# Reworked end of the attention loop: the last six tiles go through the second norm and the router in pairs, with the closing steps of every engine written out by hand

A Trainium2 kernel in raw Bass, reviewed for correctness before it was run.

## The reference

~~~python
import numpy as np
import jax
import jax.numpy as jnp
def _softmax(x, axis=-1):
    return jax.nn.softmax(x, axis=axis)
def _gelu(x):
    return jax.nn.gelu(x, approximate=True)
def _silu(x):
    return jax.nn.silu(x)
def _sigmoid(x):
    return jax.nn.sigmoid(x)
def _layernorm(x, axis=-1, eps=1e-05):
    m = jnp.mean(x, axis=axis, keepdims=True)
    v = jnp.var(x, axis=axis, keepdims=True)
    return (x - m) / jnp.sqrt(v + eps)
def _scatter_add(tgt, idx, src, axis=0):
    return tgt.at[idx].add(src)
def _segment_sum(src, seg, n):
    return jax.ops.segment_sum(src, seg, n)
kernel_name = 'mk_vit_tower_d1_tok_img768_r4_a660a4'
def setup_inputs(seed: int=0):
    np.random.seed(seed)
    _w = jnp.asarray
    def _rec_inputs():
        import jax
        import jax.numpy as jnp
        _rk = jax.random.key(seed)
        x = -0.00016672 + 0.999947 * jax.random.normal(jax.random.fold_in(_rk, 1), (64, 3, 96, 96), jnp.float32)
        return x
    x = _rec_inputs()
    def _L0_tok_setup():
        import jax, jax.numpy as jnp
        import numpy as np
        P = 16
        EMBED_DIM = 192
        key = jax.random.key(seed)
        k1, k2 = jax.random.split(key)
        x = jax.random.normal(k1, (64, 3, 96, 96), dtype=jnp.float32)
        W = jax.random.normal(k2, (3 * P * P, EMBED_DIM), dtype=jnp.float32) * (1.0 / np.sqrt(3 * P * P))
        return {'x': x, 'W': W}
    _L0_tok_all = _L0_tok_setup()
    _L0_tok_in = {k: v for k, v in _L0_tok_all.items() if k in ('W',)}
    del _L0_tok_all
    def _L0_attn_setup():
        import jax, jax.numpy as jnp
        import numpy as np
        import math
        N_EMBED = 192
        N_HEAD = 12
        BLOCK_SIZE = 512
        B, T = (4, 512)
        key = jax.random.key(seed)
        ks = jax.random.split(key, 5)
        x = jax.random.normal(ks[0], (B, T, N_EMBED), dtype=jnp.float32)
        s = 1.0 / math.sqrt(N_EMBED)
        W_attn = jax.random.uniform(ks[1], (3 * N_EMBED, N_EMBED), minval=-s, maxval=s, dtype=jnp.float32)
        b_attn = jax.random.uniform(ks[2], (3 * N_EMBED,), minval=-s, maxval=s, dtype=jnp.float32)
        W_o = jax.random.uniform(ks[3], (N_EMBED, N_EMBED), minval=-s, maxval=s, dtype=jnp.float32)
        b_o = jax.random.uniform(ks[4], (N_EMBED,), minval=-s, maxval=s, dtype=jnp.float32)
        return {'x': x, 'W_attn': W_attn, 'b_attn': b_attn, 'W_o': W_o, 'b_o': b_o}
    _L0_attn_all = _L0_attn_setup()
    _L0_attn_in = {k: v for k, v in _L0_attn_all.items() if k in ('W_attn', 'b_attn', 'W_o', 'b_o')}
    del _L0_attn_all
    def _L0_ffn_setup():
        import jax, jax.numpy as jnp
        import numpy as np
        E, C, F, K = (8, 192, 768, 2)
        key = jax.random.key(seed)
        k0, k1, k2, k3 = jax.random.split(key, 4)
        B, T = (8, 512)
        return {'x': jax.random.normal(k0, (B, T, C), jnp.float32), 'router_w': jax.random.normal(k1, (E, C), jnp.float32) * 0.02, 'w1': jax.random.normal(k2, (E, C, F), jnp.float32) * 0.02, 'b1': jnp.zeros((E, F), jnp.float32), 'w2': jax.random.normal(k3, (E, F, C), jnp.float32) * 0.02, 'b2': jnp.zeros((E, C), jnp.float32)}
    _L0_ffn_all = _L0_ffn_setup()
    _L0_ffn_in = {k: v for k, v in _L0_ffn_all.items() if k in ('router_w', 'w1', 'b1', 'w2', 'b2')}
    del _L0_ffn_all
    return {'x': x, 'L0_tok_W': _L0_tok_in['W'], 'L0_attn_W_attn': _L0_attn_in['W_attn'], 'L0_attn_b_attn': _L0_attn_in['b_attn'], 'L0_attn_W_o': _L0_attn_in['W_o'], 'L0_attn_b_o': _L0_attn_in['b_o'], 'L0_ffn_router_w': _L0_ffn_in['router_w'], 'L0_ffn_w1': _L0_ffn_in['w1'], 'L0_ffn_b1': _L0_ffn_in['b1'], 'L0_ffn_w2': _L0_ffn_in['w2'], 'L0_ffn_b2': _L0_ffn_in['b2']}
def reference(x, L0_tok_W, L0_attn_W_attn, L0_attn_b_attn, L0_attn_W_o, L0_attn_b_o, L0_ffn_router_w, L0_ffn_w1, L0_ffn_b1, L0_ffn_w2, L0_ffn_b2):
    import jax
    import jax.numpy as jnp
    def _L0_tok_ref(x, W):
        import jax, jax.numpy as jnp
        import numpy as np
        P = 16
        EMBED_DIM = 192
        B, C, H, Wd = x.shape
        xp = x.reshape(B, C, H // P, P, Wd // P, P)
        xp = jnp.transpose(xp, (0, 2, 4, 3, 5, 1))
        xp = xp.reshape(B, H // P * (Wd // P), P * P * C)
        return jnp.einsum('bnd,de->bne', xp, W)
    def _L0_attn_ref(x, W_attn, b_attn, W_o, b_o):
        import jax, jax.numpy as jnp
        import numpy as np
        import math
        N_EMBED = 192
        N_HEAD = 12
        BLOCK_SIZE = 512
        B, T = (4, 512)
        Bsz, Tlen, C = x.shape
        hd = C // N_HEAD
        qkv = x @ W_attn.T + b_attn
        q, k, v = jnp.split(qkv, 3, axis=2)
        q = q.reshape(Bsz, Tlen, N_HEAD, hd).transpose(0, 2, 1, 3)
        k = k.reshape(Bsz, Tlen, N_HEAD, hd).transpose(0, 2, 1, 3)
        v = v.reshape(Bsz, Tlen, N_HEAD, hd).transpose(0, 2, 1, 3)
        att = jnp.einsum('bhqd,bhkd->bhqk', q, k) * (1.0 / math.sqrt(hd))
        causal = jnp.tril(jnp.ones((Tlen, Tlen), dtype=bool))
        att = jnp.where(causal[None, None], att, -jnp.inf)
        att = jax.nn.softmax(att, axis=-1)
        y = jnp.einsum('bhqk,bhkd->bhqd', att, v)
        y = y.transpose(0, 2, 1, 3).reshape(Bsz, Tlen, C)
        return y @ W_o.T + b_o
    def _L0_ffn_ref(x, router_w, w1, b1, w2, b2):
        import jax, jax.numpy as jnp
        import numpy as np
        E, C, F, K = (8, 192, 768, 2)
        B, T, Cc = x.shape
        flat = x.reshape(-1, Cc)
        logits = flat @ router_w.T
        probs = jax.nn.softmax(logits.astype(jnp.float32), axis=-1)
        top_w, top_i = jax.lax.top_k(probs, K)
        top_w = (top_w / top_w.sum(-1, keepdims=True)).astype(x.dtype)
        out = jnp.zeros_like(flat)
        for e in range(E):
            w_e = jnp.sum(top_w * (top_i == e), axis=-1)[:, None]
            h = jax.nn.gelu(flat @ w1[e] + b1[e], approximate=False)
            out = out + w_e * (h @ w2[e] + b2[e])
        return out.reshape(B, T, Cc)
    h = _L0_tok_ref(x, L0_tok_W)
    h = h + _L0_attn_ref(_layernorm(h, axis=-1), L0_attn_W_attn, L0_attn_b_attn, L0_attn_W_o, L0_attn_b_o)
    h = h + _L0_ffn_ref(_layernorm(h, axis=-1), L0_ffn_router_w, L0_ffn_w1, L0_ffn_b1, L0_ffn_w2, L0_ffn_b2)
    return h
_drawn_inputs = setup_inputs
def setup_inputs(seed=0):
    import zlib
    import numpy as np
    out = dict(_drawn_inputs(seed))
    spreads = {'L0_ffn_b1': (0.0, 0.374), 'L0_ffn_b2': (0.0, 0.1)}
    factors = {}
    for name, (base, spread) in spreads.items():
        noise = np.random.default_rng([zlib.crc32(name.encode()), seed]).standard_normal(out[name].shape)
        drawn = base * np.exp(spread * noise) if base else spread * noise
        out[name] = jnp.asarray(drawn.astype(out[name].dtype))
    for name, factor in factors.items():
        out[name] = (out[name] * factor).astype(out[name].dtype)
    return out
~~~

## The kernel before

This version passed the check below.

Parts that the change does not touch are left out, as marked.

~~~python
from contextlib import ExitStack
import numpy as np
import concourse.bass as bass
from concourse import mybir
F32 = mybir.dt.float32
F16 = mybir.dt.float16
BF16 = mybir.dt.bfloat16
U32 = mybir.dt.uint32
ALU = mybir.AluOpType
ACT = mybir.ActivationFunctionType
AX = mybir.AxisListType
B, CIN, IMG, PATCH = 64, 3, 96, 16
SIDE = IMG // PATCH
T = SIDE * SIDE
C, HEADS = 192, 12
HD = C // HEADS
E, F = 8, 768
DTOK = CIN * PATCH * PATCH
KT = DTOK // 128
TI = 3
TT = TI * T
NT = -(-B // TI)
HC = C // 2
HCP = 112
CA, CB = 128, C - 128
CX = CB + 2
HH = HEADS // 2
GH = 3
NG = HEADS // GH
KEYS = GH * T
GC = GH * HD
VD = HD + 1
VG = NG * VD
WQKV = 2 * C + GH * VG
FC = F // 128
LAST = B * T - (NT - 1) * TT
TOPK = 2
ST_ = 128
NS = TOPK * B * T // ST_ + E - 1
GAP, SECOND, ROW = C, C + 1, C + 2
SPARE = NS * ST_
HALF = NT // 2
BLANK = HALF * TT
S_X, S_W = 2.0 ** 8, 2.0 ** 10
S_XW = S_X * S_W
S_Q, S_V, S_P, S_G = 2.0 ** 6, 2.0 ** 8, 2.0 ** 12, 2.0 ** 6
EPS = 1e-5
PRODUCTS = [(0, 0), (0, 1), (1, 0)]
LAST_COLUMN = 2 * 127
LOW_A = C + CB
BLOCKS = (0, LOW_A, CA)
HIGH_A, LOWER_A, BOTH_B, HIGH_B_ONES = range(4)
UP_PRODUCTS = [(0, 0, HIGH_A), (0, 0, LOWER_A), (1, 0, HIGH_A), (0, 1, BOTH_B), (1, 1, HIGH_B_ONES)]
ROUTER_PRODUCTS = UP_PRODUCTS[:4] + [(1, 1, BOTH_B)]
AHEAD = 3
XBUF = 3
WTOK_PIECES = 3
FETCHED = 7
# ... lines 59 to 61 left out
def build(nc, xt, wtok, wqkv, wo, wr, b1, w1, w2, idf, idh, selq, causal, kmask, eid,
# ... lines 63 to 65 left out
    with ctx:
        def sb(name, shape, dt=F32):
            return ctx.enter_context(nc.sbuf_tensor(name, shape, dt))
        def sem(name):
            return ctx.enter_context(nc.semaphore(name))
        HS = sb("H", [128, NT * C])
        H = HS[0:TT, :]
        XRING, VRING, XSLOTS, WSLOTS = 4, 4, 8, 3
        XN = sb("XN", [HC + 1, XRING * 4 * TT], F16)
# ... lines 75 to 78 left out
        ST = sb("ST", [TT, 2 * NT * 6])
        MEAN, VAR, DM, LNV, HV, RS = [sb(n, [TT, 2 * NT]) for n in ("MEAN", "VAR", "DM", "LNV", "HV", "RS")]
        SCALE = sb("SCALE", [128, 1])
        EPSV = sb("EPSV", [TT, 1])
        ONE = sb("ONE", [2, 128], F16)
        IDF = sb("IDF", [128, 128])
        IDH = sb("IDH", [128, 128], F16)
        SELQ = sb("SELQ", [T, 128], BF16)
        CAUS = sb("CAUS", [T, T], BF16)
        KM = sb("KM", [HC, 2])
        EID = sb("EID", [TT, E])
        WA = [sb(f"WA{p}", [HC + 1, 2 * WQKV], F16) for p in "hl"]
        WO = [sb(f"WO{p}", [HC + 1, 2 * C], F16) for p in "hl"]
        WR = [sb(f"WR{p}", [128, 2 * E], F16) for p in "hl"]
        WSTG = sb("WSTG", [128, WSLOTS * F])
        XW = KT * TT
        REG = sb("REG", [128, max((4 + XBUF) * XW, NT * ROW)])
        XHL = REG[:, 4 * XW:(4 + XBUF) * XW].bitcast(F16)
        XS = [REG[:, n * XW:(n + 1) * XW] for n in range(4)]
        XS += [W1[1][:, 2 * (E * F - n * XW):2 * (E * F - (n - 1) * XW)].bitcast(F32) for n in range(XSLOTS - 4, 0, -1)]
        RB = REG[0:TT, 0:NT * ROW]
        RBH = RB.bitcast(F16)
        KROW = 2 * 2 * TT
        KBR = sb("KBR", [128, 1500])
        KB = KBR[0:HC, 0:2 * KROW]
        WT = [W2[0][:, E * W2E - (2 - p) * KT * C:E * W2E - (1 - p) * KT * C] for p in range(2)]
# ... lines 105 to 108 left out
        YO = [after(C) for _ in range(2)]
        BEFORE = after(64).bitcast(F16)[0:TT]
        ONES = after(64).bitcast(F16)[0:TT]
        IOTA = after(64).bitcast(F16)[0:TT]
        TILENO, CODE, SPAREROW, REAL = after(NS), after(TOPK * NT)[0:TT], after(NS), after(1)[0:TT]
        EXPF, EXPI = after(NS), after(NS).bitcast(mybir.dt.int32)
        CNTI = after(E).bitcast(mybir.dt.int32)
        CUM = [after(2 * E) for _ in range(2)]
        START = after(E)
        ISFIRST, UPPER, UNUSED, TWICE, GATE = [after(NS) for _ in range(5)]
        SOURCE, TARGET = [after(NS).bitcast(U32) for _ in range(2)]
        JUNK2 = after(1)[0:1]
        UNITY = after(1)[0:TT]
        DW = TI * (TT + T)
        PTR = sb("PTR", [128, 2 * NG * DW])
        PT = [PTR[0:KEYS, p * NG * DW:(p + 1) * NG * DW].bitcast(F16) for p in range(2)]
        SMALL = [(wtok, WT, 128, KT * C), (wqkv, WA, HC + 1, 2 * WQKV), (wo, WO, HC + 1, 2 * C), (wr, WR, 128, 2 * E),
# ... lines 126 to 132 left out
        G = PTR[:, 0:2 * F]
        GP = [PTR[:, (2 + p) * F:(3 + p) * F].bitcast(F16) for p in range(2)]
        XRS = 4
        XR = [REG[:, 6 * 2 * C + n * ROW:6 * 2 * C + (n + 1) * ROW] for n in range(XRS)]
# ... lines 137 to 141 left out
        XF = [sb(f"XF{n}", [TT, 2 * C]) for n in (1, 2)]
        XP = sb("XP", [TT, 2 * 2 * C], F16)
        QM = sb("QM", [HC, 2 * 2 * DW])
        VP = sb("VP", [TT, VRING * GH * 2 * VG], F16)
        VB = sb("VB", [KEYS, VRING * TI * GH * 2 * VG], F16)
        LG = sb("LG", [TT, NT * E])
        MX = sb("MX", [TT, 2 * HEADS])
        PR = sb("PR", [TT, 2 * HEADS * T])
        RD = sb("RD", [TT, 2 * HEADS])
        YF = sb("YF", [TT, 2 * C])
        YT = sb("YT", [128, 2 * 4 * ST_], F16)
        XT = sb("XT", [128, 2 * 3 * TT], F16)
        OH = WSTG[0:TT, 0:TOPK * NT * E]
        OWN = WSTG[0:TT, TOPK * NT * E:2 * TOPK * NT * E]
        SLOTS = WSTG[0:TT, 4 * NT * E:5 * NT * E]
        CHOSEN = WSTG[0:TT, 5 * NT * E:5 * NT * E + NT * E // 2].bitcast(F16)
        SAME, REST = PR[:, 0:NT * E], PR[:, NT * E:2 * NT * E]
        PASSED = WSTG[:, 6 * NT * E:6 * NT * E + NS * (E - 1)]
        RT = PR[:, 2 * NT * E:2 * NT * E + 8 * NT]
        SLOTF, HIGH, LOW, SLOTI, BITS = [PR[:, 2 * NT * E + (8 + 2 * n) * NT:2 * NT * E + (10 + 2 * n) * NT] for n in range(5)]
        SLOTI, BITS = SLOTI.bitcast(U32), BITS.bitcast(U32)
        HSTEP = NS + 1
        APART = VP[:, 0:TOPK * NT * ST_ // 4]
        AT_LOW = PTR[0:TT, 0:TOPK * NT * ST_ // 2].bitcast(F16)
        AT_HIGH = VB[0:TT, 0:TOPK * NT * HSTEP]
        PSA = ctx.enter_context(nc.psum_tensor("PSA", [128, 8 * 512], F32))
        def bank(n, rows, cols, dt=F32):
            v = PSA[0:rows, n * 512:(n + 1) * 512]
            return (v.bitcast(dt) if dt != F32 else v)[:, 0:cols]
# ... lines 171 to 174 left out
        wtok_hi, wtok_lo = sem("wtok_hi"), sem("wtok_lo")
        x_in = [sem(f"x_in{n}") for n in range(XSLOTS)]
        xh_done, xl_done, emb_mm, h_done = [sem(n) for n in ("xh_done", "xl_done", "emb_mm", "h_done")]
        st_done, st2_done, mv_done, ln_done, rs_done = [sem(n) for n in ("st_done", "st2_done", "mv_done", "ln_done", "rs_done")]
        n1_row, n1_hi, n1_lo, n1_mm, n1_done = [sem(f"norm1_{n}") for n in ("row", "hi", "lo", "mm", "done")]
        n2_row, n2_hi, n2_lo, n2_mm, n2_done = [sem(f"norm2_{n}") for n in ("row", "hi", "lo", "mm", "done")]
        qk_mm, v_mm = sem("qk_mm"), sem("v_mm")
        qh_done, kh_done, vh_done, vl_done = sem("qh_done"), sem("kh_done"), sem("vh_done"), sem("vl_done")
        v_in = [sem(f"v_in{n}") for n in range(2)]
        s_mm, mx_done, sub_done, p_done = sem("s_mm"), sem("mx_done"), sem("sub_done"), sem("p_done")
        pt_mm, pth_done, ptl_done = sem("pt_mm"), sem("pth_done"), sem("ptl_done")
        o_mm, rd_done, yf_done = sem("o_mm"), sem("rd_done"), sem("yf_done")
        yt_mm, yth_done, ytl_done, op_mm, h2_done = [sem(n) for n in ("yt_mm", "yth_done", "ytl_done", "op_mm", "h2_done")]
# ... lines 188 to 201 left out
        CONSTS = [(IDF, idf), (IDH, idh), (SELQ, selq), (CAUS, causal), (KM, kmask), (EID, eid)]
        LATER = [(REAL, real), (BEFORE, before), (TILENO, tileno), (IOTA, iota), (CODE, codes), (SPAREROW, spare)]
        CHOICE, GATES, COUNTED = 14, 18, 17
        FILLS = 10
        V_IN = 16 * TI * GH
        RELOADS = 6
# ... lines 208 to 210 left out
        def wtok_piece(ap, n):
            cols = KT * C // WTOK_PIECES
            return ap[:, n * cols:(n + 1) * cols]
        def htile(t):
            return H[:, ds(t * C, C)]
        def xn(t, p, c):
# ... lines 217 to 235 left out
        def heads(ap):
            return ap.rearrange("p (r h k) -> p r h k", r=3, h=4)
        def two(buf, t, cols):
            return buf[:, t % 2 * cols:(t % 2 + 1) * cols]
        def y_transposed():
            return bank(7, HC, 4 * TT)[:, 2 * TT:].rearrange("p (n q) -> p n q", q=TT)
        def y_part(t, low):
            return two(YT[0:HC, :], t, 4 * ST_).rearrange("p (n q) -> p n q", q=ST_)[:, 2 * low:2 * low + 2, 0:TT]
        def rows2(t, at, cols):
            return RBH[:, t * 2 * ROW + at:t * 2 * ROW + at + cols]
        PIECES = 2 * E
        PROJ, ROUT = 208, 448
        def piece(n):
            e, half = n % PIECES, W2E // 2
            slot = n % WSLOTS * F
            if n < PIECES:
                return W1, e * F, WSTG[:, slot:slot + F]
            return W2, e * half, WSTG[:, slot:slot + half]
        def pieces(i):
            return range(max(0, 3 * i // 2), min(2 * PIECES, 3 * (i + 1) // 2))
        FIRST_NORM, GROUP, DRAIN = 8, 4, 3
        SMALL_AT, CONSTS_AT = {6: 1, 7: 2, 8: 3, 9: 4}, 10
        EMBEDDED = {11: -6, 13: -5, 15: -4, 17: -3, 19: -2, 21: -1}
        def has(t):
            return 0 <= t < NT
        def norm2_at(i):
            at = {t: t + 5 for t in range(NT)}
            at.update({t: NT - 1 + (t - (NT - 6)) // 2 for t in range(NT - 6, NT)})
            return [t for t in range(NT) if at[t] == i]
        def norm2_upto(i):
            return sum(len(norm2_at(j - 1)) for j in range(i + 1))
        def group_end(t):
            return has(t) and (t % GROUP == GROUP - 1 or t == NT - 1)
        def group(t):
            return 2 + t // GROUP
        NORMS = [(0, FIRST_NORM), (FIRST_NORM, NT)]
# ... lines 272 to 276 left out
        PARTS = [(a, a + TOPK * NT // 4) for a in range(0, TOPK * NT, TOPK * NT // 4)]
        def at_low(a, b):
            return AT_LOW.rearrange("p (n c) -> p n c", c=ST_)[:, a:b, :]
        def at_high(a, b):
            return AT_HIGH.rearrange("p (n c) -> p n c", c=HSTEP)[:, a:b, 0:NS]
        def upto(t):
            return max(0, min(t, NT))
        @block.sync
        def _(sp):
            def patches(t):
                sp.dma_start(XS[t % XSLOTS], xt[t]).then_inc(x_in[t % XSLOTS], 16)
            def values_in(t):
                need(sp, vl_done, t + 2)
                need(sp, o_mm, t - 2)
# ... lines 291 to 323 left out
            for t in range(XSLOTS, NT):
                sp.wait_ge(xl_done, t - XSLOTS + 1)
                patches(t)
            for n in range(WSLOTS):
                weights(n)
            sp.wait_ge(consts_set, FILLS)
            for i in range(-2, NT + 1):
                for n in pieces(i - 1):
                    if n + WSLOTS < 2 * PIECES:
                        weights(n + WSLOTS)
                if has(i + 2) and i % 2 == 0:
                    values_in(i + 2)
            def residual_out(a, b):
                sp.wait_ge(n2_row, b)
                sp.dma_start(hrows.rearrange("(t p) c -> p t c", p=TT)[:, a:b, :],
                             H[:, a * C:b * C].rearrange("p (t c) -> p t c", c=C)).then_inc(h_stored, 16)
            residual_out(0, 16)
            sp.wait_ge(s_mm, NT)
            for dst, src in LATER:
                sp.dma_start(dst, src).then_inc(later_in, 16)
            sp.dma_start(xrows[BLANK:BLANK + 1, :], blank).then_inc(rows_stored, 16)
            sp.wait_ge(w_lo, 2 * PIECES)
            for p in range(2):
                sp.dma_start(up_biases(p), B1[p][:, :]).then_inc(bias_in, 16)
            sp.dma_start(down_biases(0, 1), down_biases(1, 0)).then_inc(bias_in, 16)
            residual_out(16, NT)
            sp.wait_ge(n2_lo, 2 * NT)
            sp.wait_ge(route, GATES)
            for n in range(2):
                first = n * (BLANK + 1)
                part = xrows[first:first + BLANK, :].rearrange("(t p) c -> p t c", p=TT)
                for a, b in ((0, 96), (96, TT)):
                    sp.dma_start(part[a:b], RB[a:b].rearrange("p (t c) -> p t c", c=ROW)[:, n * HALF:(n + 1) * HALF]).then_inc(rows_stored, 16)
            sp.wait_ge(h_stored, 16 * 2)
            for n in range(RELOADS):
# ... lines 359 to 366 left out
            for n, (at, tokens, home) in enumerate(BATCHES):
                sp.wait_ge(summed, 2 * n + 2)
                sp.dma_start(out.rearrange("(p j) c -> p (j c)", p=128)[:, at * C:(at + tokens) * C],
                             HS[:, at * C:(at + tokens) * C]).then_inc(out_stored, 16)
            sp.wait_ge(out_stored, 16 * len(BATCHES))
        @block.gpsimd
        def _(gp):
# ... lines 374 to 378 left out
            for n, (dst, value) in enumerate(fills):
                need(gp, consts_set, n)
                nc.gpsimd.memset(dst, value).then_inc(consts_set, 1)
            def norm1_row(t):
                need(gp, rs_done, 1 if t < FIRST_NORM else 2)
                need(gp, n1_lo, t - 1)
                nc.gpsimd.tensor_scalar(two(XF[0], t, C), htile(t), MEAN[:, t:t + 1], RS[:, t:t + 1],
                                        ALU.subtract, ALU.mult).then_inc(n1_row, 1)
            def norm1_low(t):
                need(gp, n1_hi, t + 1)
                xp = two(XP, t, 2 * C)
                nc.gpsimd.tensor_tensor(xp[:, C:2 * C], two(XF[0], t, C), xp[:, 0:C], ALU.subtract).then_inc(n1_lo, 1)
            def norm2_row(t):
                need(gp, rs_done, group(t) + 1)
                need(gp, n2_lo, 2 * t - 2)
                nc.gpsimd.tensor_scalar(two(XF[1], t, C), htile(t), MEAN[:, NT + t:NT + t + 1], RS[:, NT + t:NT + t + 1],
                                        ALU.subtract, ALU.mult).then_inc(n2_row, 1)
            def norm2_low(t):
                need(gp, n2_hi, t + 1)
                x = two(XF[1], t, C)
                nc.gpsimd.tensor_tensor(rows2(t, C, CB), x[:, CA:C], rows2(t, CA, CB), ALU.subtract).then_inc(n2_lo, 1)
                nc.gpsimd.tensor_tensor(rows2(t, LOW_A, CA), x[:, 0:CA], rows2(t, 0, CA), ALU.subtract).then_inc(n2_lo, 1)
            for i in range(-6, NT + DRAIN):
                if has(i + 5):
                    norm1_low(i + 5)
                for t in norm2_at(i - 1):
                    norm2_low(t)
                if has(i + 6):
                    norm1_row(i + 6)
                for t in norm2_at(i):
                    norm2_row(t)
            gp.wait_ge(s_mm, NT)
            nc.gpsimd.memset(ONES, 1.0).then_inc(ones_set, 1)
            gp.wait_ge(ones_set, 1)
            nc.gpsimd.memset(CUM[0], 0.0).then_inc(ones_set, 1)
            gp.wait_ge(ones_set, 2)
            nc.gpsimd.memset(CUM[1], 0.0).then_inc(ones_set, 1)
            gp.wait_ge(ones_set, 3)
            nc.gpsimd.memset(UNITY, 1.0).then_inc(ones_set, 1)
            gp.wait_ge(op_mm, NT)
            gp.wait_ge(ones_set, 4)
            nc.gpsimd.memset(YT[CB:CX, :].rearrange("p (u c) -> p u c", u=2)[:, :, 3 * ST_:], S_X).then_inc(ones_set, 1)
            def gather_rows(s):
                need(gp, xr_mm, s - XRS + 1)
# ... lines 423 to 425 left out
            def store_rows(s):
                gp.wait_ge(y_done, s + 1)
                gp.indirect_dma_start(out=yrows, out_offset=bass.IndirectOffsetOnAxis(ap=TARGET[:, s:s + 1], axis=0),
                                      in_=YO[s % 2], in_offset=None).then_inc(y_stored[s % 2], 16)
            for n, (a, b) in enumerate(PARTS):
                gp.wait_ge(high_placed, n // 2 + 1)
                if n == 0:
                    gp.wait_ge(ones_set, 5)
                nc.gpsimd.tensor_tensor(at_high(a, b), at_high(a, b), CODE[:, a:b].unsqueeze(2).to_broadcast([TT, b - a, NS]),
                                        ALU.mult).then_inc(coded, 1)
            gp.wait_ge(rows_stored, 16 * 5)
            gp.wait_ge(table, 1)
            for s in range(FETCHED):
                gather_rows(s)
            gp.wait_ge(table, 8)
            for s in range(NS):
                store_rows(s)
# ... lines 443 to 445 left out
        def _(act):
            def token_weights_hi(n):
                act.wait_ge(wtok_in[n], 16)
                nc.scalar.activation(wtok_piece(WT[0], n), wtok_piece(RAW[0], n), ACT.Copy, scale=S_W).then_inc(wtok_hi, 1)
            def small_hi_part(n):
                act.wait_ge(raw_in[n], 16)
                nc.scalar.activation(SMALL[n][1][0][:, :], RAW[n], ACT.Copy, scale=S_W).then_inc(small_hi, 1)
            def patch_hi(t):
                act.wait_ge(x_in[t % XSLOTS], 16 * (t // XSLOTS + 1))
                need(act, emb_mm, t - XBUF + 1)
                nc.scalar.activation(xhl(t % XBUF, 0), XS[t % XSLOTS], ACT.Copy, scale=S_X).then_inc(xh_done, 1)
            def h_out(t):
                act.wait_ge(emb_mm, t + 1)
# ... lines 459 to 509 left out
            def y_hi(t):
                need(act, yt_mm, t + 1)
                need(act, op_mm, t - 1)
                nc.scalar.activation(y_part(t, 0), y_transposed(), ACT.Copy).then_inc(yth_done, 1)
            def step(i):
                if has(i):
                    exps(i)
# ... lines 517 to 550 left out
                    inverse_deviation(0)
                if t == CONSTS_AT:
                    act.wait_ge(consts_set, FILLS)
                if t in EMBEDDED:
                    step(EMBEDDED[t])
            inverse_deviation(1)
            for i in range(NT + DRAIN):
                step(i)
            act.wait_ge(route, 11)
            nc.scalar.activation(RT[:, NT:2 * NT], RT[:, 0:NT], ACT.Exp, scale=1 / S_XW).then_inc(gap_exp, 1)
            nc.scalar.activation(JUNK2, EPSV[0:1, :], ACT.Gelu).then_inc(gap_exp, 1)
            act.wait_ge(ones_set, 4)
            act.wait_ge(count, COUNTED)
            a, b = PARTS[-1]
            for n in range(a, b):
# ... lines 566 to 568 left out
            def hidden(s, u):
# ... lines 570 to 572 left out
                nc.scalar.activation(g.rearrange("p (h c) -> p h c", h=2),
                                     PSA[:, 2 * u * 512:(2 * u + 2) * 512].rearrange("p (h c) -> p h c", h=2)[:, :, 0:F // 2],
                                     ACT.Gelu, scale=1 / S_XW).then_inc(gelu_done, 1)
                act.wait_ge(gelu_done, s + 1)
                need(act, down_mm, s - 1)
                nc.scalar.activation(GP[0][:, u * F:(u + 1) * F], g, ACT.Copy, scale=S_G).then_inc(gh_done, 1)
            for s in range(NS):
                hidden(s, s % 2)
        @block.vector
        def _(dve):
# ... lines 583 to 593 left out
            def stats(t):
                dve.wait_ge(h_done, t + 1)
                nc.vector.bn_stats(ST[:, t * 6:t * 6 + 6], htile(t)).then_inc(st_done, 1)
            def stats2(t):
                dve.wait_ge(h2_done, t + 1)
                nc.vector.bn_stats(ST[:, (NT + t) * 6:(NT + t) * 6 + 6], htile(t)).then_inc(st2_done, 1)
            def variances(n):
                a, b = NORMS[n]
                need(dve, st_done, min(b, NT))
# ... lines 603 to 608 left out
                dve.wait_ge(mv_done, 9 * n + 3)
                nc.vector.tensor_scalar(mean, mean, 0.5, None, ALU.mult).then_inc(mv_done, 1)
                nc.vector.scalar_tensor_tensor(dm, dm, 0.25 * C, dm, ALU.mult, ALU.mult).then_inc(mv_done, 1)
                dve.wait_ge(mv_done, 9 * n + 5)
                nc.vector.tensor_tensor(var, var, dm, ALU.add).then_inc(mv_done, 1)
                dve.wait_ge(mv_done, 9 * n + 6)
                nc.vector.tensor_scalar(HV[:, a:b], var, -0.5 / (C * S_X ** 2), -0.5 * EPS / S_X ** 2, ALU.mult, ALU.add).then_inc(mv_done, 1)
            def refine(n):
                a, b = NORMS[n]
                rs, t1 = RS[:, a:b], DM[:, a:b]
                dve.wait_ge(ln_done, 2 * n + 2)
                nc.vector.tensor_tensor(t1, rs, HV[:, a:b], ALU.mult).then_inc(mv_done, 1)
                dve.wait_ge(mv_done, 9 * n + 8)
                nc.vector.tensor_tensor(t1, t1, rs, ALU.mult).then_inc(mv_done, 1)
                dve.wait_ge(mv_done, 9 * n + 9)
                nc.vector.scalar_tensor_tensor(rs, t1, 1.5, rs, ALU.add, ALU.mult).then_inc(rs_done, 1)
            def v_lo(t):
                need(dve, vh_done, t + 1)
                low(values(t)[:, :, 1, :], bank(1, TT, GH * VG).rearrange("p (h r) -> p h r", h=GH), S_V / S_XW,
                    values(t)[:, :, 0, :]).then_inc(vl_done, 1)
            def shift(t):
                need(dve, s_mm, t + 1)
                mx = two(MX, t, HEADS)
                nc.vector.tensor_reduce(mx.rearrange("p (r h) -> p r h", r=3), score_banks(), AX.X, ALU.max).then_inc(mx_done, 1)
                need(dve, mx_done, t + 1)
                need(dve, pt_mm, t - 1)
                nc.vector.tensor_tensor(heads(two(PR, t, HEADS * T)), score_banks(),
                                        mx.rearrange("p (r h) -> p r h", r=3).unsqueeze(3).to_broadcast([TT, 3, 4, T]), ALU.subtract).then_inc(sub_done, 1)
            def probs_lo(t):
                need(dve, pth_done, t + 1)
                low(diag(PT[1], t % 2, NG), bank(5, KEYS, NG * TT).rearrange("p (b q) -> p b q", q=T), S_P, diag(PT[0], t % 2, NG)).then_inc(ptl_done, 1)
            def outputs(t):
                need(dve, o_mm, t + 1)
                o = bank(6, TT, HEADS * VD).rearrange("p (h d) -> p h d", d=VD)
# ... lines 643 to 646 left out
                nc.vector.tensor_tensor(two(YF, t, C).rearrange("p (h d) -> p h d", d=HD), o[:, :, 0:HD],
                                        rd.unsqueeze(2).to_broadcast([TT, HEADS, HD]), ALU.mult).then_inc(yf_done, 1)
            def y_lo(t):
                need(dve, yth_done, t + 1)
                low(y_part(t, 1), y_transposed(), 1.0, y_part(t, 0)).then_inc(ytl_done, 1)
            def residual(t):
                need(dve, op_mm, t + 1)
                need(dve, o_mm, upto(t + 2))
                nc.vector.scalar_tensor_tensor(htile(t), bank(6, TT, 512)[:, PROJ:PROJ + C], 1 / S_XW, htile(t), ALU.mult, ALU.add).then_inc(h2_done, 1)
            def logits(t):
                need(dve, r_mm, t + 1)
                nc.vector.tensor_copy(LG[:, t * E:(t + 1) * E], bank(6, TT, 512)[:, ROUT:ROUT + E]).then_inc(lg_done, 1)
            def piece_lo(n):
                to, at, raw = piece(n)
                dve.wait_ge(w_hi, n + 1)
                rows, cols = CB if n < PIECES and n % 2 else 128, raw.shape[1]
                low(to[1][0:rows, at:at + cols], raw[0:rows], S_W, to[0][0:rows, at:at + cols]).then_inc(w_lo, 1)
            def step(i):
                if has(i):
                    shift(i)
# ... lines 667 to 693 left out
            for t in range(NT):
# ... lines 695 to 704 left out
                if t == CONSTS_AT:
                    dve.wait_ge(consts_set, FILLS)
                    dve.wait_ge(const_in, 16 * len(CONSTS))
                if t in EMBEDDED:
                    step(EMBEDDED[t])
            stats(NT - 1)
            variances(1)
            for i in range(NT + DRAIN):
                step(i)
            dve.wait_ge(lg_done, NT)
            dve.wait_ge(pt_mm, NT)
            dve.wait_ge(w_lo, 2 * PIECES)
            def routed(n):
                dve.wait_ge(route, n)
            def by_expert(ap):
                return ap.rearrange("p (t e) -> p t e", e=E)
# ... lines 721 to 725 left out
            for k, (logit, best, place) in enumerate(((LG[:, :], col[2], col[4]), (REST, col[3], col[5]))):
                n = 6 * k
                nc.vector.tensor_reduce(best, by_expert(logit), AX.X, ALU.max).then_inc(route, 1)
                routed(n + 1)
                nc.vector.tensor_tensor(by_expert(SAME), by_expert(logit), over_experts(best), ALU.is_equal).then_inc(route, 1)
                routed(n + 2)
                nc.vector.tensor_tensor(by_expert(SAME), by_expert(SAME), eid, ALU.mult).then_inc(route, 1)
                routed(n + 3)
                nc.vector.tensor_reduce(place, by_expert(SAME), AX.X, ALU.max).then_inc(route, 1)
                routed(n + 4)
                if k == 1:
                    nc.vector.tensor_tensor(col[0], col[3], col[2], ALU.subtract).then_inc(route, 1)
                nc.vector.tensor_tensor(by_expert(oh[k]), eid, over_experts(place), ALU.is_equal).then_inc(route, 1)
                routed(n + 5 + k)
                if k == 0:
                    nc.vector.scalar_tensor_tensor(REST, oh[0], -1e30, LG[:, :], ALU.mult, ALU.add).then_inc(route, 1)
                    routed(n + 6)
                else:
                    nc.vector.tensor_tensor(CHOSEN, oh[0], oh[1], ALU.add).then_inc(route, 1)
                    dve.wait_ge(later_in, 16 * len(LATER))
                    routed(n + 7)
            last = CHOSEN[:, (NT - 1) * E:NT * E]
            nc.vector.tensor_scalar(last, last, REAL[:, 0:1], None, ALU.mult).then_inc(route, 1)
            carry = RB.rearrange("p (t c) -> p t c", c=ROW)
            dve.wait_ge(gap_exp, 1)
            nc.vector.tensor_scalar(col[6], col[1], 1.0, S_G * S_W, ALU.add, ALU.mult).then_inc(route, 1)
            routed(15)
            nc.vector.reciprocal(col[6], col[6]).then_inc(route, 1)
            routed(16)
            nc.vector.tensor_tensor(carry[:, :, SECOND], col[6], col[1], ALU.mult).then_inc(route, 1)
            routed(17)
            nc.vector.tensor_tensor(carry[:, :, GAP], col[6], carry[:, :, SECOND], ALU.subtract).then_inc(route, 1)
            dve.wait_ge(rank_mm, 1)
            dve.wait_ge(ones_set, 3)
# ... lines 760 to 857 left out
        def _(pe):
# ... lines 859 to 900 left out
            def v(t):
# ... lines 902 to 908 left out
                ins.then_inc(v_mm, 1)
            def scores(t):
                need(pe, qh_done, t + 1)
                need(pe, kh_done, 2 * t + 2)
# ... lines 913 to 930 left out
                ins.then_inc(pt_mm, 1)
            def outputs(t):
                need(pe, ptl_done, t + 1)
                pe.wait_ge(v_in[t // 2 % 2], V_IN * (t // 4 + 1))
                need(pe, yf_done, t)
                need(pe, h2_done, t - 1)
                need(pe, lg_done, norm2_upto(t))
                for g in range(NG):
                    n = 0
                    o = bank(6, 128, HEADS * VD)[:, g * GH * VD:(g + 1) * GH * VD].rearrange("p (h d) -> p h d", h=GH)
                    for b in range(TI):
                        for p, q in PRODUCTS:
                            at = (t % 2 * NG + g) * DW + b * TT
                            ins = nc.tensor.matmul(o, PT[p][:, at:at + 128], value_blocks(t)[:, b, :, q, g, :],
                                                   start=n == 0, stop=n == 3 * TI - 1)
                            n += 1
                ins.then_inc(o_mm, 1)
            def transpose_y(t):
                need(pe, yf_done, t + 1)
# ... lines 950 to 954 left out
                    ins = nc.tensor.transpose(y_transposed()[:, n, :], y[:, n * HC:(n + 1) * HC], IDF[0:TT, 0:TT])
                ins.then_inc(yt_mm, 1)
            def project(t):
                need(pe, ytl_done, t + 1)
                need(pe, h2_done, t)
                need(pe, yf_done, t + 1)
                need(pe, lg_done, norm2_upto(t + 1))
                n = 0
                for c in range(2):
                    for a, b in PRODUCTS:
                        at = t % 2 * 4 * ST_ + (2 * a + c) * ST_
                        ins = nc.tensor.matmul(bank(6, TT, 512)[:, PROJ:PROJ + C], YT[0:HC + 1, at:at + TT], WO[b][:, c * C:(c + 1) * C], start=n == 0, stop=n == 5)
                        n += 1
                ins.then_inc(op_mm, 1)
            def router(i, t):
                need(pe, n2_done, t + 1)
                need(pe, lg_done, t)
                need(pe, h2_done, upto(i - 1))
                need(pe, yf_done, upto(i))
                for k, (a, c, n) in enumerate(ROUTER_PRODUCTS):
                    ins = nc.tensor.matmul(bank(6, TT, 512)[:, ROUT:ROUT + E], two(XT, t, 3 * TT)[:, n * TT:(n + 1) * TT],
                                           WR[a][:, c * E:(c + 1) * E], start=k == 0, stop=k == len(ROUTER_PRODUCTS) - 1)
                ins.then_inc(r_mm, 1)
            def unread(n):
                for _ in range(n):
                    nc.tensor.matmul(bank(1, 128, 512), W1[0][:, 0:128], W1[0][:, 0:512], start=True, stop=True)
            def step(i):
                late = i > NT - DRAIN
                if late:
                    pe.wait_ge(w_hi, PIECES)
                    need(pe, vl_done, NT)
                if has(i):
                    scores(i)
                if late and not has(i):
                    unread(4)
                if has(i - 2):
                    project(i - 2)
                if has(i - 1):
                    outputs(i - 1)
                if has(i + 3):
                    v(i + 3)
                for t in norm2_at(i - 1):
                    if late:
                        unread(10 if i == NT + DRAIN - 1 else 2)
                    norm2_transpose(i, t)
                if has(i + 2):
                    qk(i + 2, (0, 1))
                if has(i):
                    if late:
                        unread(3)
                    transpose_probs(i)
                if has(i + 2):
                    qk(i + 2, (2, 3))
                for t in norm2_at(i - 1):
                    if late:
                        unread(2)
                    router(i, t)
                if has(i + 4):
                    norm1_transpose(i + 4)
                if has(i - 1):
                    transpose_y(i - 1)
            for t in range(NT):
                embed(t)
                if t == CONSTS_AT:
                    pe.wait_ge(const_in, 16 * len(CONSTS))
                    pe.wait_ge(small_lo, len(SMALL) - 1)
                    pe.wait_ge(consts_set, FILLS)
                if t in EMBEDDED:
                    step(EMBEDDED[t])
            for i in range(NT + DRAIN):
                step(i)
            unread(22)
            pe.wait_ge(route, CHOICE)
            pe.wait_ge(ones_set, 1)
            pe.wait_ge(later_in, 16 * len(LATER))
            pe.wait_ge(n1_done, NT)
            pe.wait_ge(h2_done, NT)
            for t in range(NT):
                ins = nc.tensor.matmul(bank(7, ST_, E), ONES, CHOSEN[:, t * E:(t + 1) * E], start=t == 0, stop=t == NT - 1)
# ... lines 1034 to 1138 left out
def kernel(**inputs):
# ... lines 1140 to 1168 left out
    data = {
# ... lines 1170 to 1183 left out
        "tileno": np.tile(np.arange(NS), (ST_, 1)).astype(np.float32),
        "iota": np.tile(np.arange(128), (TT, 1)).astype(np.float16),
        "codes": np.tile(np.where(np.arange(NT) < HALF, np.arange(NT) * TT - BLANK, (np.arange(NT) - HALF) * TT + 1), TOPK)[None, :].repeat(TT, 0).astype(np.float32) + tok[:, None].astype(np.float32),
# ... lines 1187 to 1189 left out
        "eid": np.tile(E - np.arange(E), (TT, 1)).astype(np.float32),
# ... lines 1191 to 1195 left out
    for name, a in data.items():
        arrays[name] = np.ascontiguousarray(a)
        args.append(nc.dram_tensor(name, a.shape, mybir.dt.from_np(a.dtype), kind="ExternalInput").ap())
    args.append(nc.dram_tensor("hrows", (NT * TT, C), F32, kind="Internal").ap())
    args.append(nc.dram_tensor("xrows", (NT * TT + 1, ROW), F32, kind="Internal").ap())
    args.append(nc.dram_tensor("yrows", (TOPK * NT * TT + SPARE, C), F32, kind="Internal").ap())
    args.append(nc.dram_tensor("out", (B * T, C), F32, kind="ExternalOutput").ap())
# ... lines 1203 to 1206 left out
~~~

## The change

The drain iterations after the last attention tile are replaced by an explicit closing sequence on each engine. The last six tiles pass through the second layer norm, the fp16 high/low split, the transposes and the router two at a time, so each handover costs one semaphore trip per pair. Part of the late row work moves from GpSimd to the Vector engine. The last projections and router products use PSUM banks that are idle by then, and the expert-weight pieces are converted one step earlier.

~~~diff
--- before.py
+++ after.py
@@ -177,8 +177,9 @@
         xh_done, xl_done, emb_mm, h_done = [sem(n) for n in ("xh_done", "xl_done", "emb_mm", "h_done")]
         st_done, st2_done, mv_done, ln_done, rs_done = [sem(n) for n in ("st_done", "st2_done", "mv_done", "ln_done", "rs_done")]
         n1_row, n1_hi, n1_lo, n1_mm, n1_done = [sem(f"norm1_{n}") for n in ("row", "hi", "lo", "mm", "done")]
         n2_row, n2_hi, n2_lo, n2_mm, n2_done = [sem(f"norm2_{n}") for n in ("row", "hi", "lo", "mm", "done")]
+        late_row, last_lo = sem("late_row"), sem("last_lo")
         qk_mm, v_mm = sem("qk_mm"), sem("v_mm")
         qh_done, kh_done, vh_done, vl_done = sem("qh_done"), sem("kh_done"), sem("vh_done"), sem("vl_done")
         v_in = [sem(f"v_in{n}") for n in range(2)]
         s_mm, mx_done, sub_done, p_done = sem("s_mm"), sem("mx_done"), sem("sub_done"), sem("p_done")
@@ -240,8 +241,14 @@
         def y_transposed():
             return bank(7, HC, 4 * TT)[:, 2 * TT:].rearrange("p (n q) -> p n q", q=TT)
         def y_part(t, low):
             return two(YT[0:HC, :], t, 4 * ST_).rearrange("p (n q) -> p n q", q=ST_)[:, 2 * low:2 * low + 2, 0:TT]
+        def pair_rows(t, at, cols):
+            return RBH.rearrange("p (t r) -> p t r", r=2 * ROW)[:, t:t + 2, at:at + cols]
+        def pair_source(t):
+            return XF[1] if t != PAIRS[1][0] else XF[0]
+        def pair_bank(t):
+            return 2 if t == PAIRS[1][0] else 0
         def rows2(t, at, cols):
             return RBH[:, t * 2 * ROW + at:t * 2 * ROW + at + cols]
         PIECES = 2 * E
         PROJ, ROUT = 208, 448
@@ -251,18 +258,18 @@
             if n < PIECES:
                 return W1, e * F, WSTG[:, slot:slot + F]
             return W2, e * half, WSTG[:, slot:slot + half]
         def pieces(i):
-            return range(max(0, 3 * i // 2), min(2 * PIECES, 3 * (i + 1) // 2))
-        FIRST_NORM, GROUP, DRAIN = 8, 4, 3
+            return range(max(0, 3 * (i + 1) // 2), max(0, min(2 * PIECES, 3 * (i + 2) // 2)))
+        FIRST_NORM, GROUP = 8, 4
+        PAIRED = NT - 6
+        PAIRS = [(t, t + 1) for t in range(PAIRED, NT, 2)]
         SMALL_AT, CONSTS_AT = {6: 1, 7: 2, 8: 3, 9: 4}, 10
         EMBEDDED = {11: -6, 13: -5, 15: -4, 17: -3, 19: -2, 21: -1}
         def has(t):
             return 0 <= t < NT
         def norm2_at(i):
-            at = {t: t + 5 for t in range(NT)}
-            at.update({t: NT - 1 + (t - (NT - 6)) // 2 for t in range(NT - 6, NT)})
-            return [t for t in range(NT) if at[t] == i]
+            return [i - 5] if 5 <= i < PAIRED + 5 else []
         def norm2_upto(i):
             return sum(len(norm2_at(j - 1)) for j in range(i + 1))
         def group_end(t):
             return has(t) and (t % GROUP == GROUP - 1 or t == NT - 1)
@@ -280,8 +287,12 @@
         def at_high(a, b):
             return AT_HIGH.rearrange("p (n c) -> p n c", c=HSTEP)[:, a:b, 0:NS]
         def upto(t):
             return max(0, min(t, NT))
+        def project_bank(t):
+            return 5 if t == NT - 2 else 6
+        def router_bank(t):
+            return 3 if t >= PAIRED - 1 else 6
         @block.sync
         def _(sp):
             def patches(t):
                 sp.dma_start(XS[t % XSLOTS], xt[t]).then_inc(x_in[t % XSLOTS], 16)
@@ -326,16 +337,16 @@
                 patches(t)
             for n in range(WSLOTS):
                 weights(n)
             sp.wait_ge(consts_set, FILLS)
-            for i in range(-2, NT + 1):
+            for i in range(-2, NT):
                 for n in pieces(i - 1):
                     if n + WSLOTS < 2 * PIECES:
                         weights(n + WSLOTS)
                 if has(i + 2) and i % 2 == 0:
                     values_in(i + 2)
             def residual_out(a, b):
-                sp.wait_ge(n2_row, b)
+                sp.wait_ge(h2_done, b)
                 sp.dma_start(hrows.rearrange("(t p) c -> p t c", p=TT)[:, a:b, :],
                              H[:, a * C:b * C].rearrange("p (t c) -> p t c", c=C)).then_inc(h_stored, 16)
             residual_out(0, 16)
             sp.wait_ge(s_mm, NT)
@@ -346,9 +357,10 @@
             for p in range(2):
                 sp.dma_start(up_biases(p), B1[p][:, :]).then_inc(bias_in, 16)
             sp.dma_start(down_biases(0, 1), down_biases(1, 0)).then_inc(bias_in, 16)
             residual_out(16, NT)
-            sp.wait_ge(n2_lo, 2 * NT)
+            sp.wait_ge(n2_lo, 2 * (NT - 2))
+            sp.wait_ge(last_lo, 2)
             sp.wait_ge(route, GATES)
             for n in range(2):
                 first = n * (BLANK + 1)
                 part = xrows[first:first + BLANK, :].rearrange("(t p) c -> p t c", p=TT)
@@ -397,17 +409,26 @@
                 need(gp, n2_hi, t + 1)
                 x = two(XF[1], t, C)
                 nc.gpsimd.tensor_tensor(rows2(t, C, CB), x[:, CA:C], rows2(t, CA, CB), ALU.subtract).then_inc(n2_lo, 1)
                 nc.gpsimd.tensor_tensor(rows2(t, LOW_A, CA), x[:, 0:CA], rows2(t, 0, CA), ALU.subtract).then_inc(n2_lo, 1)
-            for i in range(-6, NT + DRAIN):
+            def pair_low(t):
+                gp.wait_ge(n2_hi, t + 2)
+                x = pair_source(t).rearrange("p (t c) -> p t c", c=C)
+                nc.gpsimd.tensor_tensor(pair_rows(t, C, CB), x[:, :, CA:C], pair_rows(t, CA, CB), ALU.subtract).then_inc(n2_lo, 2)
+                nc.gpsimd.tensor_tensor(pair_rows(t, LOW_A, CA), x[:, :, 0:CA], pair_rows(t, 0, CA), ALU.subtract).then_inc(n2_lo, 2)
+            for i in range(-6, NT):
                 if has(i + 5):
                     norm1_low(i + 5)
                 for t in norm2_at(i - 1):
                     norm2_low(t)
                 if has(i + 6):
                     norm1_row(i + 6)
                 for t in norm2_at(i):
                     norm2_row(t)
+            for t in PAIRS[0]:
+                norm2_row(t)
+            pair_low(PAIRS[0][0])
+            pair_low(PAIRS[1][0])
             gp.wait_ge(s_mm, NT)
             nc.gpsimd.memset(ONES, 1.0).then_inc(ones_set, 1)
             gp.wait_ge(ones_set, 1)
             nc.gpsimd.memset(CUM[0], 0.0).then_inc(ones_set, 1)
@@ -553,10 +574,33 @@
                     act.wait_ge(consts_set, FILLS)
                 if t in EMBEDDED:
                     step(EMBEDDED[t])
             inverse_deviation(1)
-            for i in range(NT + DRAIN):
+            def pair_hi(t):
+                if t == PAIRS[0][0]:
+                    act.wait_ge(n2_row, t + 2)
+                else:
+                    act.wait_ge(late_row, t + 2 - PAIRS[1][0])
+                nc.scalar.activation(pair_rows(t, 0, C), pair_source(t).rearrange("p (t c) -> p t c", c=C), ACT.Copy).then_inc(n2_hi, 2)
+            def pair_out(t):
+                act.wait_ge(n2_mm, t + 2)
+                act.wait_ge(r_mm, t)
+                nc.scalar.activation(XT[:, :], bank(pair_bank(t), 128, 6 * TT, F16), ACT.Copy).then_inc(n2_done, 2)
+            for i in range(NT - 1):
                 step(i)
+            exps(NT - 1)
+            norm2_out(PAIRED - 1)
+            probs_hi(NT - 1)
+            y_hi(NT - 2)
+            inverse_deviation(group(NT - 3))
+            y_hi(NT - 1)
+            pair_hi(PAIRS[0][0])
+            inverse_deviation(group(NT - 1))
+            pair_hi(PAIRS[1][0])
+            pair_out(PAIRS[0][0])
+            pair_hi(PAIRS[2][0])
+            pair_out(PAIRS[1][0])
+            pair_out(PAIRS[2][0])
             act.wait_ge(route, 11)
             nc.scalar.activation(RT[:, NT:2 * NT], RT[:, 0:NT], ACT.Exp, scale=1 / S_XW).then_inc(gap_exp, 1)
             nc.scalar.activation(JUNK2, EPSV[0:1, :], ACT.Gelu).then_inc(gap_exp, 1)
             act.wait_ge(ones_set, 4)
@@ -650,13 +694,34 @@
                 need(dve, yth_done, t + 1)
                 low(y_part(t, 1), y_transposed(), 1.0, y_part(t, 0)).then_inc(ytl_done, 1)
             def residual(t):
                 need(dve, op_mm, t + 1)
-                need(dve, o_mm, upto(t + 2))
-                nc.vector.scalar_tensor_tensor(htile(t), bank(6, TT, 512)[:, PROJ:PROJ + C], 1 / S_XW, htile(t), ALU.mult, ALU.add).then_inc(h2_done, 1)
+                if t < NT - 2:
+                    need(dve, o_mm, t + 2)
+                nc.vector.scalar_tensor_tensor(htile(t), bank(project_bank(t), TT, 512)[:, PROJ:PROJ + C], 1 / S_XW, htile(t), ALU.mult, ALU.add).then_inc(h2_done, 1)
             def logits(t):
                 need(dve, r_mm, t + 1)
-                nc.vector.tensor_copy(LG[:, t * E:(t + 1) * E], bank(6, TT, 512)[:, ROUT:ROUT + E]).then_inc(lg_done, 1)
+                nc.vector.tensor_copy(LG[:, t * E:(t + 1) * E], bank(router_bank(t), TT, 512)[:, ROUT:ROUT + E]).then_inc(lg_done, 1)
+            def pair_logits(t):
+                dve.wait_ge(r_mm, t + 2)
+                nc.vector.tensor_copy(LG[:, t * E:(t + 2) * E], bank(router_bank(t), TT, 512)[:, ROUT:ROUT + 2 * E]).then_inc(lg_done, 2)
+            def late_rows(t):
+                dve.wait_ge(rs_done, group(t) + 1)
+                if t == PAIRS[1][0]:
+                    dve.wait_ge(n1_hi, NT)
+                    dve.wait_ge(n1_lo, NT)
+                else:
+                    dve.wait_ge(n2_hi, t - 2)
+                    dve.wait_ge(n2_lo, 2 * (t - 2))
+                for n in range(2):
+                    x = pair_source(t)[:, n * C:(n + 1) * C]
+                    nc.vector.tensor_scalar(x, htile(t + n), MEAN[:, NT + t + n:NT + t + n + 1], RS[:, NT + t + n:NT + t + n + 1],
+                                            ALU.subtract, ALU.mult).then_inc(late_row, 1)
+            def last_low(t):
+                dve.wait_ge(n2_hi, t + 2)
+                x = pair_source(t).rearrange("p (t c) -> p t c", c=C)
+                nc.vector.tensor_tensor(pair_rows(t, C, CB), x[:, :, CA:C], pair_rows(t, CA, CB), ALU.subtract).then_inc(last_lo, 1)
+                nc.vector.tensor_tensor(pair_rows(t, LOW_A, CA), x[:, :, 0:CA], pair_rows(t, 0, CA), ALU.subtract).then_inc(last_lo, 1)
             def piece_lo(n):
                 to, at, raw = piece(n)
                 dve.wait_ge(w_hi, n + 1)
                 rows, cols = CB if n < PIECES and n % 2 else 128, raw.shape[1]
@@ -708,10 +773,34 @@
                 if t in EMBEDDED:
                     step(EMBEDDED[t])
             stats(NT - 1)
             variances(1)
-            for i in range(NT + DRAIN):
+            for i in range(NT - 1):
                 step(i)
+            for n in pieces(NT - 2):
+                piece_lo(n)
+            shift(NT - 1)
+            residual(NT - 3)
+            outputs(NT - 2)
+            stats2(NT - 3)
+            probs_lo(NT - 1)
+            logits(PAIRED - 1)
+            y_lo(NT - 2)
+            variances(group(NT - 3))
+            outputs(NT - 1)
+            refine(group(NT - 3))
+            y_lo(NT - 1)
+            residual(NT - 2)
+            stats2(NT - 2)
+            residual(NT - 1)
+            stats2(NT - 1)
+            variances(group(NT - 1))
+            late_rows(PAIRS[1][0])
+            refine(group(NT - 1))
+            late_rows(PAIRS[2][0])
+            last_low(PAIRS[2][0])
+            for t, _ in PAIRS:
+                pair_logits(t)
             dve.wait_ge(lg_done, NT)
             dve.wait_ge(pt_mm, NT)
             dve.wait_ge(w_lo, 2 * PIECES)
             def routed(n):
@@ -933,9 +1022,9 @@
                 need(pe, ptl_done, t + 1)
                 pe.wait_ge(v_in[t // 2 % 2], V_IN * (t // 4 + 1))
                 need(pe, yf_done, t)
                 need(pe, h2_done, t - 1)
-                need(pe, lg_done, norm2_upto(t))
+                need(pe, lg_done, min(norm2_upto(t), PAIRED - 1))
                 for g in range(NG):
                     n = 0
                     o = bank(6, 128, HEADS * VD)[:, g * GH * VD:(g + 1) * GH * VD].rearrange("p (h d) -> p h d", h=GH)
                     for b in range(TI):
@@ -957,53 +1046,76 @@
             def project(t):
                 need(pe, ytl_done, t + 1)
                 need(pe, h2_done, t)
                 need(pe, yf_done, t + 1)
-                need(pe, lg_done, norm2_upto(t + 1))
+                need(pe, lg_done, min(norm2_upto(t + 1), PAIRED - 1))
                 n = 0
                 for c in range(2):
                     for a, b in PRODUCTS:
                         at = t % 2 * 4 * ST_ + (2 * a + c) * ST_
-                        ins = nc.tensor.matmul(bank(6, TT, 512)[:, PROJ:PROJ + C], YT[0:HC + 1, at:at + TT], WO[b][:, c * C:(c + 1) * C], start=n == 0, stop=n == 5)
+                        ins = nc.tensor.matmul(bank(project_bank(t), TT, 512)[:, PROJ:PROJ + C], YT[0:HC + 1, at:at + TT], WO[b][:, c * C:(c + 1) * C], start=n == 0, stop=n == 5)
                         n += 1
                 ins.then_inc(op_mm, 1)
+            def pair_transpose(t):
+                if t == PAIRS[2][0]:
+                    pe.wait_ge(last_lo, 2)
+                else:
+                    pe.wait_ge(n2_lo, 2 * (t + 2))
+                pe.wait_ge(qh_done, NT)
+                pe.wait_ge(kh_done, 2 * NT)
+                pe.wait_ge(sub_done, NT)
+                if t == PAIRS[2][0]:
+                    pe.wait_ge(n2_done, PAIRS[1][0])
+                for m in range(2):
+                    for n, at in enumerate(BLOCKS):
+                        ins = nc.tensor.transpose(bank(pair_bank(t), 128, 6 * TT, F16)[:, (3 * m + n) * TT:(3 * m + n + 1) * TT],
+                                                  rows2(t + m, at, 128), IDH[0:TT, 0:TT])
+                ins.then_inc(n2_mm, 2)
+            def pair_router(t):
+                pe.wait_ge(n2_done, t + 2)
+                pe.wait_ge(lg_done, t)
+                for m in range(2):
+                    for k, (a, c, n) in enumerate(ROUTER_PRODUCTS):
+                        ins = nc.tensor.matmul(bank(router_bank(t), TT, 512)[:, ROUT + m * E:ROUT + (m + 1) * E],
+                                               two(XT, t + m, 3 * TT)[:, n * TT:(n + 1) * TT],
+                                               WR[a][:, c * E:(c + 1) * E], start=k == 0, stop=k == len(ROUTER_PRODUCTS) - 1)
+                ins.then_inc(r_mm, 2)
             def router(i, t):
                 need(pe, n2_done, t + 1)
                 need(pe, lg_done, t)
-                need(pe, h2_done, upto(i - 1))
-                need(pe, yf_done, upto(i))
+                if t < PAIRED - 1:
+                    need(pe, h2_done, upto(i - 1))
+                    need(pe, yf_done, upto(i))
+                else:
+                    pe.wait_ge(sub_done, NT)
                 for k, (a, c, n) in enumerate(ROUTER_PRODUCTS):
-                    ins = nc.tensor.matmul(bank(6, TT, 512)[:, ROUT:ROUT + E], two(XT, t, 3 * TT)[:, n * TT:(n + 1) * TT],
+                    ins = nc.tensor.matmul(bank(router_bank(t), TT, 512)[:, ROUT:ROUT + E], two(XT, t, 3 * TT)[:, n * TT:(n + 1) * TT],
                                            WR[a][:, c * E:(c + 1) * E], start=k == 0, stop=k == len(ROUTER_PRODUCTS) - 1)
                 ins.then_inc(r_mm, 1)
             def unread(n):
                 for _ in range(n):
                     nc.tensor.matmul(bank(1, 128, 512), W1[0][:, 0:128], W1[0][:, 0:512], start=True, stop=True)
             def step(i):
-                late = i > NT - DRAIN
+                late = i == NT - 2
                 if late:
                     pe.wait_ge(w_hi, PIECES)
                     need(pe, vl_done, NT)
-                if has(i):
-                    scores(i)
-                if late and not has(i):
-                    unread(4)
+                scores(i)
                 if has(i - 2):
                     project(i - 2)
                 if has(i - 1):
                     outputs(i - 1)
                 if has(i + 3):
                     v(i + 3)
                 for t in norm2_at(i - 1):
                     if late:
-                        unread(10 if i == NT + DRAIN - 1 else 2)
+                        unread(2)
                     norm2_transpose(i, t)
                 if has(i + 2):
                     qk(i + 2, (0, 1))
-                if has(i):
-                    if late:
-                        unread(3)
-                    transpose_probs(i)
+                if late:
+                    unread(3)
+                transpose_probs(i)
                 if has(i + 2):
                     qk(i + 2, (2, 3))
                 for t in norm2_at(i - 1):
                     if late:
@@ -1012,18 +1124,51 @@
                 if has(i + 4):
                     norm1_transpose(i + 4)
                 if has(i - 1):
                     transpose_y(i - 1)
+            def early(i):
+                if has(i + 3):
+                    v(i + 3)
+                if has(i + 2):
+                    qk(i + 2, (0, 1))
+                    qk(i + 2, (2, 3))
+                if has(i + 4):
+                    norm1_transpose(i + 4)
             for t in range(NT):
                 embed(t)
                 if t == CONSTS_AT:
                     pe.wait_ge(const_in, 16 * len(CONSTS))
                     pe.wait_ge(small_lo, len(SMALL) - 1)
                     pe.wait_ge(consts_set, FILLS)
                 if t in EMBEDDED:
-                    step(EMBEDDED[t])
-            for i in range(NT + DRAIN):
+                    early(EMBEDDED[t])
+            for i in range(NT - 1):
                 step(i)
+            scores(NT - 1)
+            project(NT - 3)
+            outputs(NT - 2)
+            norm2_transpose(NT - 1, PAIRED - 1)
+            unread(1)
+            transpose_probs(NT - 1)
+            transpose_y(NT - 2)
+            router(NT - 1, PAIRED - 1)
+            unread(3)
+            outputs(NT - 1)
+            project(NT - 2)
+            unread(2)
+            transpose_y(NT - 1)
+            unread(3)
+            project(NT - 1)
+            unread(11)
+            pair_transpose(PAIRS[0][0])
+            unread(4)
+            pair_router(PAIRS[0][0])
+            pair_transpose(PAIRS[1][0])
+            unread(1)
+            pair_transpose(PAIRS[2][0])
+            pair_router(PAIRS[1][0])
+            unread(1)
+            pair_router(PAIRS[2][0])
             unread(22)
             pe.wait_ge(route, CHOICE)
             pe.wait_ge(ones_set, 1)
             pe.wait_ge(later_in, 16 * len(LATER))
~~~

## The check

The check is the build for the chip, then a run in the instruction-level simulator with its race detector on. The run must end, and the outputs must be finite and agree with the reference within bounds. The ways it can end:

A. it passes
B. a data race: two accesses to the same memory (SBUF, PSUM or DRAM) that nothing orders, a PSUM bank conflict among them
C. a semaphore race: a wait that different increments can meet, or an increment or clear that is not ordered with a wait and can change what the wait sees
D. deadlock or hang: instructions wait on each other for ever, whether the build finds the cycle, the simulator stops, or the run times out
E. NaN or inf turns up in an output or on the way
F. wrong values: finite, but they differ from the reference by more than the check allows
G. a read of memory that was never written or still holds another tile's data, or an access out of bounds
H. the build refuses the kernel: no space, an operand or instruction that the hardware rules do not allow, or a check of the builder such as low-precision accumulation
I. the chip stops the program with an error

## The review, before the run

With `NT` = 22 and `PAIRED` = 16, the pairs are (16,17), (18,19) and (20,21). `norm2_at` covers tiles 0–15 at steps 5–20.

**Semaphore totals**
- `n2_row` reaches 18, and `pair_hi(16)` waits for 18. `late_row` reaches 4, with waits at 2 and 4.
- `n2_hi` goes 16, 18, 20, 22. `pair_low` and `last_low` wait for `t + 2`.
- `n2_lo` is 32 after tile 15. Each `pair_low` adds 2+2, giving 36 and 40. PE waits for `2 * (t + 2)`, and SP waits for 40 plus `last_lo` 2.
- `n2_mm`, `n2_done`, `r_mm` and `lg_done` go from 16 in twos to 22. Each has one producing engine, so no wait can be met by a foreign increment.
- `mv_done` counts nine per group. `variances(6)`, `refine(6)`, `variances(7)`, `refine(7)` stay in that order.

**PSUM banks**
- Bank 6: `outputs(21)` waits for `h2_done` 20 and `yf_done` 21. `project(21)` waits for `yf_done` 22. Clamping `lg_done` to 15 is right because `router(21, 15)` now writes bank 3.
- Bank 5: `project(20)` follows `outputs(21)` on PE, which waited for `ptl_done` 22, so both readers of the transposed probabilities are finished. PE writes the bank again only after `pe.wait_ge(h2_done, NT)`, which covers the read by `residual(20)`, so dropping its `o_mm` wait is safe.
- Bank 3: `router(21, 15)` waits for `sub_done` 22. Each pair's router waits for `lg_done >= t`, so the previous logits have been read. The second `start` in the bank clears written-bits, not data (the Trainium skill, "PSUM — Partial Sum Buffer"), and the first group is already complete.
- Banks 0 and 2: `pair_transpose` waits for all of `qh_done`, `kh_done` and `sub_done`. `router(21, 15)` has already waited for `n2_done` 16. Reuse of bank 0 by pair 20 waits for `n2_done` 18, which is `pair_out(16)`.
- Six blocks of 108 fp16 take 1296 bytes. Every start is 4-byte aligned and every run is even.

**SBUF reuse**
- `XF[0]`: `late_rows(18)` waits for `n1_hi` and `n1_lo` at 22.
- `XF[1]`: `late_rows(20)` waits for `n2_hi` 18 and `n2_lo` 36, so both readers of pair 16 are done.
- `XT`: `pair_out` waits for `r_mm >= t`.
- `H` is stored after `h2_done`. Before the reload SP also waits for `n2_lo` 40 and `last_lo` 2, which imply that every norm read of `H` has finished.
- `RBH` columns 0–191, 192–255 and 256–383 are disjoint, and the gate columns start at 384.

**Cycles among engines**
- `inverse_deviation(6)` precedes `y_hi(21)`, and `variances(6)` precedes DVE `outputs(21)`. `refine(6)` then releases GpSimd's rows 16 and 17.
- `pair_out(16)` needs `pair_transpose(16)` and `r_mm` 16, and on ACT it stands behind `pair_hi(18)`. `pair_hi(20)` needs `late_rows(20)`, which needs pair 16 and `refine(7)`. `last_low(20)` then frees PE's third transpose.
- `pair_router(18)` comes after that transpose and needs `pair_logits(16)`, which DVE reaches after `last_low`. `pair_out(20)` needs `r_mm` 20. The chain closes without a loop.

**Weight pieces**
- New `pieces(i)` equals old `pieces(i + 1)`, so `pieces(20)` is [31]. SP runs to `pieces(20)`.
- DVE does piece 31 explicitly, which implies that its step uses `pieces(i - 1)`. ACT has no leftover piece, so its hidden step must use `pieces(i)`; otherwise `piece_lo(31)` would wait for ever.
- The old loop bounds agree with that reading. Piece 0's high half now falls in the embed phase, but it goes to `W1[0]`, and the patch slots are at the end of `W1[1]`.

**Numerics**
The formulas are the same. `late_rows` and `last_low` only change engine, and the logits keep their order.

**Least trust**
Two points rest on the builder. One is `pair_source(t).rearrange(...)` called on a tensor handle rather than a slice. The other is compute increments of 2, where the visible compute code used 1. The next risk is the hidden bank of `norm2_transpose` and the hidden ACT `step`, though the explicit waits cover banks 0 and 2–4.

A 78%, B 6%, C 2%, D 5%, E 1%, F 2%, G 1%, H 4%, I 1%.
Forecast: A

## The result

The version passed the check. It also gave the right result on a Trainium2 chip.

## Why

The version passed the check and gave the right result on the chip. No run with a part taken out is shown, so every slip named below is reasoning and was not run. With `NT` = 22 and `PAIRED` = 16, the pairs start at tiles 16, 18 and 20.

**Order on the Vector engine.** `refine(group(NT - 1))` produces the eighth `rs_done`, and `late_rows(PAIRS[2][0])` behind it waits for `group(t) + 1` = 8. Swapped, the engine would wait for an instruction behind the wait. `last_low(PAIRS[2][0])` also stands before the `pair_logits` loop. Placed after it, the loop would stop at `dve.wait_ge(r_mm, t + 2)` with 20. That needs `pair_router(18)`, which PE issues after `pair_transpose(20)`, and that needs `last_lo` 2 from the instruction held behind the loop.

The `rs_done` wait orders a reader behind a writer on its own engine. It is still needed, because the Trainium skill ("VectorE: DVE Perf Modes") says the drain between Vector instructions does not make a read after a write safe.

**Counts.** `mv_done` is waited for as `9 * n + k`. The order `variances(6)`, `refine(6)`, `variances(7)`, `refine(7)` keeps those numbers true. `variances(7)` before `refine(6)` would hang: its `dve.wait_ge(mv_done, 9 * n + 3)` asks for 66, which counts the two increments of `refine(6)`, held behind it on the same engine.

`n2_lo` stands at 32 after tile 15, and the two instructions of each `pair_low` add 2 each, giving 36 and 40. These are the values of `pe.wait_ge(n2_lo, 2 * (t + 2))`. The last pair counts on `last_lo` instead, so the Vector engine's `last_low` does not add to the `n2_lo` that GpSimd counts.

**Attention banks.** `project(NT - 2)` now comes after `outputs(NT - 1)` on PE and writes bank 5. `outputs(21)` waited for `ptl_done` 22, so both readers of the transposed probabilities are done. Its own wait on `yf_done` is only for 21. Left in bank 6, it could have written while the Vector engine's `outputs(21)` still read that bank. `project(21)` stays in bank 6 but waits for `yf_done` 22.

`residual(20)` and `residual(21)` no longer wait for `o_mm`. Their `op_mm` values come from PE instructions that already follow `outputs(21)`, the last of the attention outputs.

**Router bank.** `router(21, 15)` waits for `sub_done` 22 before it writes bank 3. Each `pair_router(t)` waits for `lg_done` at `t`, so the previous logits have left the bank. The two products of a pair share the bank but run one after the other, with `m` as the outer loop. With `k` outside, the second `start` would clear the first group's written-bits, and its next product would overwrite the partial sum.

**SBUF reuse.** Pair 16 uses `XF[1]`, pair 18 uses `XF[0]`, and pair 20 uses `XF[1]` again. The last reuse is guarded by `n2_hi` 18 and `n2_lo` 36, and the `XF[0]` use by `n1_hi` and `n1_lo` at 22. `XT` is rewritten whole only after `act.wait_ge(r_mm, t)`. The pair views rely on each pair starting at an even tile, which 16 does.

**Stores.** SP waits for `n2_lo` 40 and `last_lo` 2. Through `n2_hi` these imply that the high halves are written and that `H` has been read by the norm.

**Not settled.** `score_banks`, `norm2_transpose` and most of the ACT and Vector `step` are left out. That banks 0, 2 and 3 are free, and that the shifted `pieces` meet their high halves, is supported by the pass and the visible waits, not by those lines. A right result on the chip says nothing about margins.

## On a chip

The version gave the right result on a Trainium2 chip, so for that run the question is closed. In general engines must be kept apart on one PSUM bank and quadrant by waits and not by timing, since the chip does not arbitrate such accesses but reports an error and mostly spoils the data; this rests on the Trainium skill's page "PSUM — Partial Sum Buffer". Here the waits on `ptl_done`, `yf_done`, `sub_done` and `lg_done` are among those in the code that give that order.

## The review in hindsight

The forecast was right. The step that decided it was "The chain closes without a loop", together with the totals for `n2_lo` with `last_lo`, `n2_hi`, `n2_mm` and `lg_done`, which were worked out as numbers for all three pairs.

The two builder doubts, `.rearrange` on a tensor handle and compute increments of 2, were reasonable to flag and are answered by the pass.

One real gap is that the review justified dropping the `o_mm` wait only for `residual(20)` in bank 5. `residual(21)` reads bank 6, where the reason differs: `op_mm` 22 comes from a PE instruction after `outputs(21)`, and the later PE code waits for `h2_done` at `NT`. The conclusion stands. The reading of the hidden ACT `step` was an inference, and the review said so.

## What to carry to other kernels

When the tail of a pipelined loop is unrolled by hand, write each engine's new order in a column and check that no wait is met only by something further down the same column. Recount every semaphore whose step size or producer changed, and give work that moves to another engine its own semaphore. When a wait is dropped because a result moved to another PSUM bank, name the last reader of that bank and the wait that covers it. When two accumulations, each with its own start, share a bank and quadrant, keep them one after the other, since a second start clears the first one's written-bits.
